# A change to a kernel

A Trainium2 kernel in Tile. Each change is traced through the code before it is run; then its result is given, and at the end why.

## The inputs

From the reference program:

~~~python
kernel_name = 'mk_gnn_ffn_d4_gnn_r16_cf23c2'
~~~

The reference program's inputs, by name, type and shape:

~~~text
x: float32 [625, 512]
src: int32 [10000]
dst: int32 [10000]
edge_weight: float32 [10000]
L0_gnn_W: float32 [512, 512]
L0_gnn_b: float32 [512]
L0_ffn_ln1_g: float32 [512]
L0_ffn_ln1_b: float32 [512]
L0_ffn_Wq: float32 [512, 512]
L0_ffn_bq: float32 [512]
L0_ffn_Wk: float32 [512, 512]
L0_ffn_bk: float32 [512]
L0_ffn_Wv: float32 [512, 512]
L0_ffn_bv: float32 [512]
L0_ffn_Wo: float32 [512, 512]
L0_ffn_bo: float32 [512]
L0_ffn_gate_W: float32 [512, 8]
L0_ffn_gate_b: float32 [8]
L0_ffn_W1: float32 [8, 512, 2048]
L0_ffn_b1: float32 [8, 2048]
L0_ffn_W2: float32 [8, 2048, 512]
L0_ffn_b2: float32 [8, 512]
L1_gnn_W: float32 [512, 512]
L1_gnn_b: float32 [512]
L1_ffn_ln_g: float32 [512]
L1_ffn_ln_b: float32 [512]
L1_ffn_wg_group: float32 [512, 4]
L1_ffn_wg_inner: float32 [4, 512, 8]
L1_ffn_W1: float32 [4, 8, 512, 128]
L1_ffn_b1: float32 [4, 8, 128]
L1_ffn_W2: float32 [4, 8, 128, 512]
L1_ffn_b2: float32 [4, 8, 512]
L1_ffn_gln_g: float32 [4, 512]
L1_ffn_gln_b: float32 [4, 512]
L2_gnn_gate_W: float32 [512, 4]
L2_gnn_gate_b: float32 [4]
L2_gnn_Wl: float32 [4, 2, 512, 512]
L2_gnn_bl: float32 [4, 2, 512]
L2_gnn_Wr: float32 [4, 2, 512, 512]
L2_ffn_W_ih: float32 [4, 2048, 512]
L2_ffn_W_hh: float32 [4, 2048, 512]
L2_ffn_b_ih: float32 [4, 2048]
L2_ffn_b_hh: float32 [4, 2048]
L2_ffn_W_sel: float32 [4, 1536]
L2_ffn_b_sel: float32 [4]
L3_gnn_W1: float32 [512, 1024]
L3_gnn_b1: float32 [1024]
L3_gnn_W2: float32 [1024, 512]
L3_gnn_b2: float32 [512]
L3_ffn_pos_w: float32 [512, 1, 3]
L3_ffn_pos_b: float32 [512]
L3_ffn_qkv_w: float32 [1536, 512]
L3_ffn_qkv_b: float32 [1536]
L3_ffn_wo_w: float32 [512, 512]
L3_ffn_wo_b: float32 [512]
~~~

## The kernel

This version passes the check below. Parts that the changes do not touch are left out, as marked.

~~~python
from contextlib import ExitStack
import concourse.bass as bass
import concourse.tile as tile
from concourse import mybir
from concourse.bass import ds
from concourse._compat import with_exitstack
F32 = mybir.dt.float32
F16 = mybir.dt.float16
BF16 = mybir.dt.bfloat16
I32 = mybir.dt.int32
U32 = mybir.dt.uint32
U16 = mybir.dt.uint16
AF = mybir.ActivationFunctionType
ALU = mybir.AluOpType
AX = mybir.AxisListType
ET = mybir.EngineType
PSUM = bass.MemoryType.PSUM
DRAM = bass.MemoryType.DRAM
N, D, P, NT = 625, 512, 125, 5
KC = D // 128
HALVES = ((0, 313), (313, 312))
# ... lines 22 to 30 left out
SLOTS = 128
RING = 6
# ... lines 33 to 35 left out
class Ctx:
    def __init__(self, tc, ins, out, stack):
        self.tc, self.nc, self.ins, self.out = tc, tc.nc, ins, out
# ... lines 39 to 41 left out
        self.dram = pool("scratch", 1, space=DRAM)
        self.stack = stack
        self.open_mid("right")
        part = self.keep.tile([128, 1], F32, name="part")
        nc.gpsimd.iota(part, pattern=[[0, 1]], base=0, channel_multiplier=1,
                       allow_small_or_imprecise_dtypes=True)
        self.ident = self.keep.tile([128, 128], F32, name="ident")
        nc.vector.tensor_scalar(self.ident, self.iota[:, :128], part, None, op0=ALU.is_equal)
        self.ones = self.keep.tile([128, 128], F32, name="ones")
# ... lines 51 to 57 left out
        self.weights = pool(self.outer, "weights", 3)
        self.small = pool(self.outer, "small", 2)
        mid = pool(self.inner, "mid", 1)
        self.iota = mid.tile([128, N], F32, name="iota")
        self.nc.gpsimd.iota(self.iota, pattern=[[1, N]], base=0, channel_multiplier=0,
                            allow_small_or_imprecise_dtypes=True)
        self.x = mid.tile([P, NT, D], F32, name="x")
    def weight(self, src, a, behind=None):
        t = self.weights.tile([128, 2048], F32, name="w")
        v = t.rearrange("p (a b) -> p a b", a=a)
        if behind is not None:
            self.nc.vector.tensor_copy(t[0:1, 0:1], behind)
        self.nc.sync.dma_start(v, src)
        return v
    def row_bcast(self, pool, src, n, name, bufs=None):
        t = pool.tile([128, n], F32, name=name, **({"bufs": bufs} if bufs else {}))
        self.nc.scalar.dma_start(t, bass.AP(tensor=src.tensor, offset=src.offset, ap=[[0, 128], [1, n]]))
        return t
    def columns(self, pool, ps, src, n, name):
        rows = self.small.tile([128, 128], F32, name="rows")
        self.nc.scalar.dma_start(rows[:n], src)
        return self.flip(pool, ps, rows, n, name)
    def flip(self, pool, ps, rows, n, name):
        pt = ps.tile([128, 512], F32, name="pt")
# ... lines 82 to 94 left out
    def seen(self, t):
        nc = self.nc
        if t == 0:
            self.norm = [self.small.tile([P, NT, n], F32, name="seen" + k) for k, n in (("mv", 2), ("r", 1))]
        mv, r = self.norm
        st = self.small.tile([P, 6], F32, name="seenst")
        v = self.small.tile([P, 1], F32, name="seenv")
        nc.vector.bn_stats(st, self.x[:, t])
        nc.vector.bn_aggr(mv[:, t], st)
        nc.vector.tensor_scalar_add(v, mv[:, t, 1:2], EPS)
        self.rsqrt(r[:, t], v, [P, 1])
    def normed(self, dst):
        mv, r = self.norm
        for t in range(NT):
            self.nc.vector.tensor_scalar(dst[:, t], self.x[:, t], mv[:, t, 0:1], r[:, t], op0=ALU.subtract, op1=ALU.mult)
    def layernorm(self, dst, src, g=None, b=None, st=None):
        nc = self.nc
        mv = self.small.tile([P, NT, 2], F32, name="ln_mv")
# ... lines 113 to 132 left out
            pt = ps.tile([128, 512], F32, name="pt")
# ... lines 134 to 137 left out
    def copy(self, turn, dst, src):
        if turn % 2:
            self.nc.scalar.copy(dst, src)
        else:
            self.nc.vector.tensor_copy(dst, src)
    def top8(self, values, n, pool):
        nc = self.nc
        mx = pool.tile([P, n, 8], F32, name="top_v")
        at = pool.tile([P, n, 8], U32, name="top_i")
        for i in range(n):
            nc.vector.max(mx[:, i], values[:, i])
            nc.vector.max_index(at[:, i], mx[:, i], values[:, i])
        atf = pool.tile([P, n, 8], F32, name="top_f")
        nc.vector.tensor_copy(atf, at)
        return mx, atf
    def one_hot(self, out, atf, i, weight, n):
        nc = self.nc
        cols = self.iota[:P, None, :8].to_broadcast([P, n, 8])
        nc.vector.tensor_tensor(out, cols, atf[:, :, i:i + 1].to_broadcast([P, n, 8]), ALU.is_equal)
        nc.vector.tensor_tensor(out, out, weight.to_broadcast([P, n, 8]), ALU.mult)
# ... lines 158 to 161 left out
    def by_parts(self, dst, src):
        for a, b in ((0, 112), (112, P)):
            self.nc.sync.dma_start(dst[a:b], src[a:b])
# ... lines 165 to 176 left out
    def linear(self, out, xT, t, w, start=True, stop=True):
# ... lines 178 to 181 left out
    def linear_T(self, out, xT, n0, w, wt, c, start=True, stop=True):
        k_n = wt.shape[1]
        for k in range(k_n):
            self.nc.tensor.matmul(out, wt[:, k, c * 128:(c + 1) * 128], xT[:, k, n0:n0 + w],
                                  start=start and k == 0, stop=stop and k == k_n - 1)
    def attention(self, qT, kT, v, wo, scale, topk, finish):
        nc, tc = self.nc, self.tc
        PAIRS = HEADS // 2
# ... lines 190 to 299 left out
def graph_and_L0_gnn(C):
    nc, tc, I = C.nc, C.tc, C.ins
    W0, W1 = 512, N - 512
    with ExitStack() as st:
        E = st.enter_context
        pool = E(tc.tile_pool(name="g", bufs=1))
        T = lambda shape, name, dtype=F32: pool.tile(shape, dtype, name=name)
# ... lines 307 to 313 left out
        iota = T([P, N], "iota16", F16)
# ... lines 315 to 322 left out
        key = T([P, 3, EC], "key")
# ... lines 324 to 330 left out
        slots = T([P, NT, 3, CAP], "slots")
# ... lines 332 to 335 left out
        parts = T([P, NT, 3, CAP], "parts")
        late = T([P, EC], "late")
# ... lines 338 to 369 left out
        count, weighted = T([P, NT, N], "count"), T([P, NT, N], "weighted")
# ... lines 371 to 373 left out
        bias = C.row_bcast(pool, I["L0_gnn_b"], D, "bias")
# ... lines 375 to 384 left out
        with ExitStack() as st2:
            hot = st2.enter_context(tc.tile_pool(name="g_hot", bufs=8))
            pse = st2.enter_context(tc.tile_pool(name="g_ps", bufs=2, space=PSUM))
# ... lines 388 to 417 left out
        number = nc.values_load(some, min_val=0, max_val=EDGES, skip_runtime_bounds_check_because="a number of edges")
        with tc.If(number > 0):
            with ExitStack() as st2:
                lpool = st2.enter_context(tc.tile_pool(name="g_late", bufs=1))
                hot = st2.enter_context(tc.tile_pool(name="g_hot", bufs=2))
                pse = st2.enter_context(tc.tile_pool(name="g_ps", bufs=1, space=PSUM))
# ... lines 424 to 450 left out
        ps = E(tc.tile_pool(name="g_ps2", bufs=3, space=PSUM))
        drow, inv, trow, srow = (T([P, N], k) for k in ("drow", "inv", "trow", "srow"))
        m, sym, m0 = (T([P, NT, N], k) for k in ("m", "sym", "m0"))
        xT = T([128, KC, N], "xT")
# ... lines 455 to 459 left out
            pr = ps.tile([128, 512], F32, name="pt")
# ... lines 461 to 480 left out
            pr = ps.tile([128, 512], F32, name="pt")
# ... lines 482 to 493 left out
            pt = ps.tile([128, 512], F32, name="pt")
# ... lines 495 to 498 left out
            ph = ps.tile([128, 512], F32, name="pt")
            C.linear(ph[:P], xT, t, w)
            nc.vector.tensor_add(h[:, t], ph[:P], bias[:P])
        C.stats = C.small.tile([P, NT, 6], F32, name="ln_st")
        def layer(t):
            po = ps.tile([128, 512], F32, name="pt")
# ... lines 505 to 512 left out
        for n0, w_ in HALVES:
# ... lines 514 to 531 left out
def L0_ffn(C):
    nc, tc, I = C.nc, C.tc, C.ins
    E8, FF = 8, 2048
    W = lambda name: I["L0_ffn_" + name]
    C.ahead = C.stack.enter_context(ExitStack())
    ahead = C.ahead.enter_context(tc.tile_pool(name="ahead", bufs=1))
    with ExitStack() as st:
        E = st.enter_context
        pool = E(tc.tile_pool(name="a", bufs=1))
        xn = pool.tile([P, NT, D], F32, name="xn")
        ring = E(tc.tile_pool(name="a_w", bufs=RING))
        parts = [(e, q, n) for e in range(E8) for q in range(4) for n in ("W1", "W2")]
        loaded = {}
        def load(upto):
            for key in parts[len(loaded):upto]:
                e, q, n = key
                src = W(n)[e, :, q * 512:(q + 1) * 512] if n == "W1" else W(n)[e, q * 512:(q + 1) * 512, :]
                w = ring.tile([128, KC, 512], F32, name="ring")
                nc.sync.dma_start(w, src.rearrange("(k p) n -> p k n", p=128))
                loaded[key] = w
        nodes = C.dram.tile([N, D], F32, name="nodes")
        made = C.dram.tile([E8 * SLOTS + N, D], F32, name="made")
        zero = pool.tile([128, D], F32, name="zero")
        nc.gpsimd.memset(zero, 0.0)
        load(RING)
        C.layernorm(xn, C.x, st=C.stats)
        t_tok = pool.tile([P, NT, D], F32, name="t_tok")
        with ExitStack() as st2:
            apool = st2.enter_context(tc.tile_pool(name="aa", bufs=1))
# ... lines 561 to 563 left out
            with tc.tile_pool(name="a_ps", bufs=2, space=PSUM) as ps:
                xT = apool.tile([128, KC, N], F32, name="xT")
                C.feature_major(ps, xT, xn)
                bo = C.row_bcast(pool, W("bo"), D, "bias", 2)
                for t in range(NT):
                    nc.gpsimd.tensor_add(xn[:, t], xn[:, t], bo[:P])
                for dst, w, b in ((qT, "Wq", "bq"), (kT, "Wk", "bk")):
                    wt = C.weight(W(w).rearrange("(k p) n -> p k n", p=128), KC)
                    col = C.columns(pool, ps, W(b).rearrange("(c p) -> c p", p=128), KC, "col_" + b)
                    for c in range(KC):
                        for n0, n in HALVES:
                            pq = ps.tile([128, 512], F32, name="pq")
                            C.linear_T(pq[:, :n], xT, n0, n, wt, c)
                            nc.scalar.activation(dst[:, c, n0:n0 + n], pq[:, :n], AF.Identity,
                                                 bias=col[:, c:c + 1])
                wt = C.weight(W("Wv").rearrange("(k p) n -> p k n", p=128), KC)
                bv = C.row_bcast(pool, W("bv"), D, "bias", 2)
                for t in range(NT):
                    pv = ps.tile([P, D], F32, name="pv")
                    C.linear(pv, xT, t, wt)
                    nc.vector.tensor_add(v[:, t], pv, bv[:P])
            wt = C.weight(W("Wo").rearrange("(k p) n -> p k n", p=128), KC)
            g = C.row_bcast(pool, W("ln1_g"), D, "ln_g")
            b = C.row_bcast(pool, W("ln1_b"), D, "ln_b")
            st_ = C.small.tile([P, NT, 6], F32, name="ln_st")
# ... lines 589 to 594 stand in the diff
                    nc.vector.tensor_add(part, part, out[half])
                nc.vector.bn_stats(st_[:, t], xn[:, t])
            C.attention(qT, kT, v, wt, 1.0 / 8.0, False, finish)
            C.layernorm(t_tok, xn, g, b, st_)
            for p0, p1 in ((0, 112), (112, P)):
                nc.sync.dma_start(nodes.rearrange("(t p) d -> p t d", p=P)[p0:p1], t_tok[p0:p1])
        tT = pool.tile([128, KC, N], F32, name="tT")
        sel = pool.tile([P, NT, E8], F32, name="sel")
        late = pool.tile([P, NT], F32, name="late")
        most = pool.tile([1, 1], I32, name="most")
        with ExitStack() as st2:
            E2 = st2.enter_context
            rpool = E2(tc.tile_pool(name="a_r", bufs=1))
            R = lambda shape, name: rpool.tile(shape, F32, name=name)
            beyond = R([P, NT], "beyond")
            nc.gpsimd.iota(beyond, pattern=[[P, NT]], base=E8 * SLOTS, channel_multiplier=1,
                           allow_small_or_imprecise_dtypes=True)
            place = R([128, E8], "place")
            nc.gpsimd.iota(place, pattern=[[SLOTS, E8]], base=0, channel_multiplier=1,
                           allow_small_or_imprecise_dtypes=True)
            before = R([P, P], "before")
            nc.vector.tensor_scalar(before, C.iota[:P, :P], place[:P, 0:1], None, op0=ALU.is_gt)
            to = rpool.tile([P, NT], U32, name="to")
            node, part = R([P, NT], "node"), R([P, NT], "part")
            ids = rpool.tile([P, NT, 2], BF16, name="ids")
            nc.gpsimd.iota(node, pattern=[[P, NT]], base=0, channel_multiplier=1,
                           allow_small_or_imprecise_dtypes=True)
# ... lines 622 to 627 left out
            slots = rpool.tile([P, E8 * SLOTS], F16, name="slots")
            nc.gpsimd.iota(slots, pattern=[[1, E8 * SLOTS]], base=0, channel_multiplier=0,
                           allow_small_or_imprecise_dtypes=True)
            G = rpool.tile([P, NT, E8 * SLOTS], BF16, name="G")
            who_f, who = R([SLOTS, E8], "who_f"), rpool.tile([SLOTS, E8], U32, name="who")
            xg = R([128, KC, E8 * SLOTS], "xg")
# ... lines 634 to 641 left out
                pg = ps.tile([P, NT, E8], F32, name="pg", bufs=1)
# ... lines 643 to 657 left out
                pn = ps.tile([P, 2, NT, E8], F32, name="pn", bufs=1)
# ... lines 659 to 674 left out
                pw = ps.tile([SLOTS, E8, 2], F32, name="pw", bufs=1)
# ... lines 676 to 680 left out
                at_e = [work.tile([SLOTS, D], F32, name="at_e", bufs=E8) for e in range(E8)]
# ... lines 682 to 684 left out
                top = pool.tile([1, 1], F32, name="top")
# ... lines 686 to 693 left out
                    pt = ps.tile([128, 512], F32, name="pt")
# ... lines 695 to 698 left out
                    pt = ps.tile([128, 512], F32, name="pt")
# ... lines 700 to 711 left out
            def first(e, q):
                load(parts.index((e, q, "W1")) + 1 + RING)
                w1 = loaded[e, q, "W1"]
                ph = ps_h.tile([128, 4, SLOTS], F32, name="ph")
                for c in range(4):
                    for k in range(KC):
                        nc.tensor.matmul(ph[:, c], w1[:, k, c * 128:(c + 1) * 128], xg[:, k, e * SLOTS:(e + 1) * SLOTS],
                                         start=k == 0, stop=k == KC - 1)
                hid = work.tile([128, 4, SLOTS], F32, name="hid")
                for c in range(4):
                    f = e * 16 + q * 4 + c
                    nc.scalar.activation(hid[:, c], ph[:, c], AF.Gelu_apprx_tanh, bias=b1[:, f:f + 1])
                state[e, q] = hid
            def second(e, q):
                load(parts.index((e, q, "W2")) + 1 + RING)
                hid, w2 = state[e, q], loaded[e, q, "W2"]
                if q == 0:
                    state[e] = ps_y.tile([128, D], F32, name="y")
                for c in range(4):
                    nc.tensor.matmul(state[e][:SLOTS], hid[:, c], w2[:, c, :], start=q == 0 and c == 0,
                                     stop=q == 3 and c == 3)
                if q == 3 and e == E8 - 1:
                    taken()
                if q == 3:
                    b2 = C.row_bcast(work, W("b2")[e], D, "b2")
                    ys = work.tile([128, D], F32, name="ys")
                    nc.vector.tensor_add(ys[:SLOTS], state[e][:SLOTS], b2[:SLOTS])
                    if e < E8 - 1:
                        nc.sync.dma_start(made[e * SLOTS:(e + 1) * SLOTS], ys[:SLOTS])
                    else:
                        state[e] = ys
            def take():
                for t in range(NT):
                    nc.gpsimd.indirect_dma_start(out=yt[:, t], out_offset=None, in_=made[:, :],
                                                 in_offset=bass.IndirectOffsetOnAxis(ap=to[:, t:t + 1], axis=0))
# ... lines 747 to 765 left out
        count = nc.values_load(most, min_val=0, max_val=N, skip_runtime_bounds_check_because="a number of nodes")
        with tc.If(count > SLOTS):
            L0_late(C, pool, tT, sel)
def L0_late(C, pool, tT, sel):
    nc, tc = C.nc, C.tc
    E8 = 8
    W = lambda name: C.ins["L0_ffn_" + name]
    with ExitStack() as st:
        E = st.enter_context
        pool = E(tc.tile_pool(name="al", bufs=1))
        out = pool.tile([P, NT, D], F32, name="out")
        with tc.tile_pool(name="al_ps", bufs=2, space=PSUM) as ps:
            selT = pool.tile([E8, NT, P], F32, name="selT")
            b2 = pool.tile([E8, D], F32, name="b2")
            nc.scalar.dma_start(b2, W("b2"))
            for t in range(NT):
                pt = ps.tile([128, 512], F32, name="pt")
                nc.tensor.transpose(pt[:E8, :P], sel[:, t], C.ident[:P, :P])
                nc.vector.tensor_copy(selT[:, t], pt[:E8, :P])
                po = ps.tile([P, D], F32, name="po")
# ... lines 786 to 788 left out
        hid_pool = E(tc.tile_pool(name="al_hid", bufs=2))
        ps_h = E(tc.tile_pool(name="al_ps_h", bufs=3, space=PSUM))
        ps_o = E(tc.tile_pool(name="al_ps_o", bufs=1, space=PSUM))
        for e in range(E8):
            acc = [ps_o.tile([P, D], F32, name=f"eo{t}") for t in range(NT)]
            for q in range(4):
                w1 = C.weight(W("W1")[e, :, q * 512:(q + 1) * 512].rearrange("(k p) n -> p k n", p=128), KC)
                w2 = C.weight(W("W2")[e, q * 512:(q + 1) * 512, :].rearrange("(k p) n -> p k n", p=128), KC)
                for c in range(4):
                    f = q * 4 + c
                    hid = hid_pool.tile([128, N], F32, name="hid")
                    for n0, n in HALVES:
                        ph = ps_h.tile([128, 512], F32, name="ph")
                        C.linear_T(ph[:, :n], tT, n0, n, w1, c)
                        nc.scalar.activation(hid[:, n0:n0 + n], ph[:, :n], AF.Gelu_apprx_tanh,
                                             bias=b1[:, e * 16 + f:e * 16 + f + 1])
# ... lines 805 to 812 left out
def L1_gnn(C):
    nc, tc, I = C.nc, C.tc, C.ins
    with ExitStack() as st:
        E = st.enter_context
        pool = E(tc.tile_pool(name="b", bufs=1))
        ps = E(tc.tile_pool(name="b_ps", bufs=2, space=PSUM))
        bias = C.row_bcast(pool, I["L1_gnn_b"], D, "bias")
        m = C.load_graph(pool, "weighted")
        xn = pool.tile([P, NT, D], F32, name="xn")
        C.layernorm(xn, C.x)
        xT = pool.tile([128, KC, N], F32, name="xT")
        C.feature_major(ps, xT, xn)
        w = C.w_next
        h = pool.tile([P, NT, D], F32, name="h")
        for t in range(NT):
            ph = ps.tile([P, D], F32, name="ph")
            C.linear(ph, xT, t, w)
            C.copy(t, h[:, t], ph)
        for t in range(NT):
            po = ps.tile([P, D], F32, name="ph")
            C.aggregate(po, m, t, h)
            y = pool.tile([P, D], F32, name="y", bufs=2)
            nc.vector.tensor_add(y, po, bias[:P])
            nc.vector.scalar_tensor_tensor(y, y, 0.0, xn[:, t], op0=ALU.max, op1=ALU.add)
            nc.vector.tensor_add(C.x[:, t], C.x[:, t], y)
            C.seen(t)
    C.ahead.close()
# ... lines 840 to 858 stand in the diff
            nc.scalar.dma_start(wg, W("wg_group").rearrange("(k p) g -> p k g", p=128))
            wi = pool.tile([128, KC, G, EX], F32, name="wi")
# ... lines 861 to 991 stand in the diff
    W = lambda name: I["L2_gnn_" + name]
    with ExitStack() as st:
        E = st.enter_context
        pool = E(tc.tile_pool(name="d", bufs=1))
        m = C.load_graph(pool, "mean")
        xn = pool.tile([P, NT, D], F32, name="xn")
        C.normed(xn)
        xT = pool.tile([128, KC, N], F32, name="xT")
        aT = pool.tile([128, KC, N], F32, name="aT")
        with tc.tile_pool(name="d_ps", bufs=2, space=PSUM) as ps:
            C.feature_major(ps, xT, xn)
            gw = pool.tile([128, KC, EX], F32, name="gw")
            nc.scalar.dma_start(gw, W("gate_W").rearrange("(k p) e -> p k e", p=128))
            gb = C.row_bcast(pool, W("gate_b"), EX, "gb")
            pg = ps.tile([P, NT, EX], F32, name="pg")
            for t in range(NT):
                C.linear(pg[:, t], xT, t, gw)
            pr = pool.tile([P, NT, 8], F32, name="probs")
            nc.vector.memset(pr, -1.0)
            p4 = pool.tile([P, NT, EX], F32, name="p4")
            nc.vector.tensor_tensor(p4, pg, gb[:P, None, :].to_broadcast([P, NT, EX]), ALU.add)
            mx = pool.tile([P, NT], F32, name="gmax")
            nc.vector.reduce_max(mx, p4, axis=AX.X)
# ... lines 1015 to 1019 left out
            tv, tf = C.top8(pr, NT, pool)
            gate = pool.tile([P, NT, 8], F32, name="gate")
            second = pool.tile([P, NT, 8], F32, name="second")
# ... lines 1023 to 1027 left out
        work = E(tc.tile_pool(name="d_work", bufs=2))
        ps_h = E(tc.tile_pool(name="d_ps_h", bufs=3, space=PSUM))
        ps_o = E(tc.tile_pool(name="d_ps_o", bufs=4, space=PSUM))
# ... lines 1031 to 1035 left out
                    ph = ps_h.tile([128, 512], F32, name="ph")
# ... lines 1037 to 1044 left out
                po = ps_o.tile([P, D], F32, name="po")
# ... lines 1046 to 1048 left out
                po = ps_o.tile([P, D], F32, name="po")
# ... lines 1050 to 1059 left out
def L2_ffn(C):
    nc, tc, I = C.nc, C.tc, C.ins
    S = 4
    W = lambda name: I["L2_ffn_" + name]
# ... lines 1064 to 1066 left out
    with ExitStack() as st:
        E = st.enter_context
# ... lines 1069 to 1086 left out
        with ExitStack() as st2:
            E2 = st2.enter_context
            p2 = E2(tc.tile_pool(name="e_in", bufs=1))
            x_1 = p2.tile([128, KC, N + 1], F32, name="xT")
# ... lines 1091 to 1115 left out
            pt = ps.tile([128, 512], F32, name="pt")
            nc.tensor.transpose(pt[:, :64], b[:, 0], C.ident[:64, :64])
            bias = p2.tile([128, 64], F32, name="bias")
# ... lines 1119 to 1127 left out
                pt = ps.tile([128, 512], F32, name="pt")
# ... lines 1129 to 1150 left out
                            pg = ps.tile([128, 512], F32, name="pg")
# ... lines 1152 to 1176 left out
        state = st1.enter_context(tc.tile_pool(name="e_state", bufs=1))
# ... lines 1178 to 1191 left out
def recurrence(C, pool, ps, wp, wo, wsel, gx, xs, hist):
# ... lines 1193 to 1223 left out
    nums = [getattr(v, "num", v) for v in sem.values()]
# ... lines 1225 to 1228 left out
    loaded = [nc.alloc_semaphore(f"lstm_dma{i}") for i in range(2)]
    free = [[nc.alloc_semaphore(f"lstm_free_{k}{i}") for k in ("dve", "act")] for i in range(2)]
    def fetch(b):
        return (nc.sync.dma_start(gxb[b % 2].rearrange("p a u c -> p a (u c)"),
                                  gx[:, :, :, b * STEPS * 4:(b + 1) * STEPS * 4].rearrange("s q p f -> p (s q) f")),
                nc.sync.dma_start(xsb[b % 2], xs[0:1, b * STEPS * ROW:((b + 1) * STEPS + 1) * ROW]))
    fetch(0)
    fetch(1)
    with tc.tile_critical():
        with nc.Block() as block:
            @block.sync
            def _(sync):
                for b in range(2, BLOCKS):
                    for f in free[b % 2]:
                        sync.wait_ge(f, b // 2)
                    for d in fetch(b):
                        d.then_inc(loaded[b % 2], 16)
            @block.gpsimd
            def _(pool):
                with pool.Fori(0, N):
# ... lines 1249 to 1251 left out
                    pool.sem_inc(sem["cl"])
# ... lines 1253 to 1255 left out
            def _(pe):
# ... lines 1257 to 1260 left out
                def logits():
# ... lines 1262 to 1270 left out
                    m.then_inc(sem["lg"])
# ... lines 1272 to 1287 left out
                def guessed(e):
# ... lines 1289 to 1295 left out
                    with body(f"rest{e}"):
                        turn(e, range(FIRST, 11))
                        pe.wait_ge(sem["cl"], 1).then_inc(sem["cl"], -1)
# ... lines 1299 to 1329 left out
            def _(act):
                for n in range(N):
                    b, u = divmod(n, STEPS)
                    if b >= 2 and u == 0:
                        act.wait_ge(loaded[b % 2], 32 * (b // 2))
                    act.wait_ge(sem["ga0"], 1).then_inc(sem["ga0"], -1)
                    act.copy(xrow[:, :S], xsb[b % 2][:, (u + 1) * ROW:(u + 1) * ROW + S]).then_inc(sem["x"])
# ... lines 1337 to 1346 left out
            def _(dve):
                wait = lambda k, n=1: dve.wait_ge(sem[k], n)
                def index():
                    wait("lg")
                    dve.max(mx, lg).then_inc(sem["mx"])
                    wait("mx")
                    dve.max_index(ix, mx, lg).then_inc(sem["ix"])
# ... lines 1354 to 1360 left out
                for b in range(BLOCKS):
                    if b >= 2:
                        dve.wait_ge(loaded[b % 2], 32 * (b // 2))
                    gxs = gxb[b % 2].rearrange("p (e g) u c -> p e g u c", e=S)
                    with dve.Fori(0, STEPS) as u:
# ... lines 1366 to 1381 left out
                        dve.reduce_sum(ga, col[:, :12, ::GAP], axis=AX.X).then_inc(sem["ga"])
                        wait("o")
                        dve.transpose(col[:, 12:, :32], po.rearrange("p (s r) -> p s r", r=32)).then_inc(sem["to"])
# ... lines 1385 to 1387 left out
                        wait("to")
                        dve.tensor_tensor(go, col[:, 12:, 0], col[:, 12:, 3 * GAP], ALU.add).then_inc(sem["ao"])
# ... lines 1390 to 1396 left out
                        dve.tensor_tensor(hT, th, so, ALU.mult).then_inc(sem["h"])
                        wait("h")
                        dve.tensor_tensor(r1, hT, upper[:, :, 0], ALU.subtract).then_inc(sem["r"])
                        wait("r")
                        dve.tensor_tensor(r2, r1, upper[:, :, GAP], ALU.subtract).then_inc(sem["hb"])
# ... lines 1402 to 1406 left out
        for k in list(sem.values()) + loaded + free[0] + free[1]:
            nc.gpsimd.sem_clear(k)
def L3_gnn(C):
    nc, tc, I = C.nc, C.tc, C.ins
    W = lambda name: I["L3_gnn_" + name]
# ... lines 1412 to 1540 left out
~~~

## The check

Each version is built for the chip and then run in the instruction-level simulator with its race detector on. The run must end, and the outputs must be finite and agree with the reference within bounds. A version can fail by a data race, a semaphore race, a deadlock, NaN or inf, wrong values, a read of memory that it has not written, or a refusal by the build. The simulator fills memory that was never written with NaN and refuses most reads of bytes that still belong to an earlier tile. Tile gives a tile its slot at its first write; tiles of one tag take their slots in the order in which the code first writes them, while other ready work may be reordered; a deadlock over slots is found when the kernel is built. The race detector takes semaphore waits and drains, with what follows from them, as order. Queue order serves between TensorE's matmuls and transposes, except in the row-tile case below; on another engine it does not order a compute instruction's write after an earlier compute instruction's read, whatever the distance. It also counts as data races, when nothing orders them, two engines on one PSUM bank and 32-partition quadrant, reads included; two matmuls from different row tiles of one tiling mode into one bank and quadrant; and two Pool instructions in which different Q7 cores both read or both write the same 16 partitions, the cores being counted from each operand's start partition. A wait on an engine's compute instruction covers its earlier compute instructions. Most reads of SBUF or PSUM bytes last written under another tensor's name are refused, padding included.

## Change 1, to the kernel above

~~~diff
--- before.py
+++ after.py
@@ -589,6 +589,10 @@
             for r in range((E8 - 1) * SLOTS, E8 * SLOTS + N, 128):
                 n = min(128, E8 * SLOTS + N - r)
                 nc.sync.dma_start(made[r:r + n], zero[:n])
+            C.made1 = C.dram.tile([4 * N + 32 * SLOTS, D], F32, name="made1")
+            for r in range(0, 4 * N, 128):
+                n = min(128, 4 * N - r)
+                nc.sync.dma_start(C.made1[r:r + n], zero[:n])
             def finish(t, out):
                 for half in range(2):
                     part = xn[:, t, half * 256:(half + 1) * 256]
@@ -840,19 +844,73 @@
 def L1_ffn(C):
     nc, tc, I = C.nc, C.tc, C.ins
     G, EX, NG = 4, 8, 5
+    ALL = G * EX
     W = lambda name: I["L1_ffn_" + name]
     with ExitStack() as st:
         E = st.enter_context
         pool = E(tc.tile_pool(name="c", bufs=1))
+        R = lambda shape, name: pool.tile(shape, F32, name=name)
+        ring = E(tc.tile_pool(name="c_w", bufs=RING))
+        parts = [(g, q, n) for g in range(G) for q in range(2) for n in ("W1", "W2")]
+        loaded = {}
+        def load(upto):
+            for key in parts[len(loaded):upto]:
+                g, q, n = key
+                w = ring.tile([128, 4, 512], F32, name="ring")
+                src = W(n)[g, 4 * q:4 * q + 4]
+                if n == "W1":
+                    nc.sync.dma_start(w, src.rearrange("e (p k) h -> p e (k h)", p=128))
+                else:
+                    nc.sync.dma_start(w, src.rearrange("e h d -> h e d"))
+                loaded[key] = w
+        nodes = C.dram.tile([N, D], F32, name="nodes1")
+        DENSE = G * N
+        made = C.made1
         xin = pool.tile([P, NT, D], F32, name="xin")
         C.normed(xin)
         z = pool.tile([P, NT, D], F32, name="z")
         C.layernorm(z, xin, C.row_bcast(pool, W("ln_g"), D, "ln_g"), C.row_bcast(pool, W("ln_b"), D, "ln_b"))
+        C.by_parts(nodes.rearrange("(t p) d -> p t d", p=P), z)
+        load(RING)
         zT = pool.tile([128, KC, N], F32, name="zT")
         lg = pool.tile([P, NT, NG, EX], F32, name="lg")
         nc.vector.memset(lg, FAR)
-        with tc.tile_pool(name="c_ps", bufs=2, space=PSUM) as ps:
-            xT = pool.tile([128, KC, N], F32, name="xT")
+        part, offs, beyond = R([128, 1], "part"), R([P, NT, G, 2], "offs"), R([P, 2, NT], "beyond")
+        small_iota = dict(allow_small_or_imprecise_dtypes=True)
+        nc.gpsimd.iota(part, pattern=[[0, 1]], base=0, channel_multiplier=1, **small_iota)
+        nc.gpsimd.iota(offs, pattern=[[0, NT], [EX, G], [0, 2]], base=0, channel_multiplier=0, **small_iota)
+        nc.gpsimd.iota(beyond, pattern=[[0, 2], [P, NT]], base=0, channel_multiplier=1, **small_iota)
+        ids, high = R([P, 2, NT], "ids"), R([P, NT], "high")
+        nc.vector.tensor_scalar(high, beyond[:, 0], 256.0, 256.0, op0=ALU.is_ge, op1=ALU.mult)
+        nc.vector.tensor_scalar(ids[:, 0], beyond[:, 0], 512.0, 256.0, op0=ALU.is_ge, op1=ALU.mult)
+        nc.vector.tensor_add(ids[:, 0], ids[:, 0], high)
+        nc.vector.tensor_sub(ids[:, 1], beyond[:, 0], ids[:, 0])
+        slots = pool.tile([P, SLOTS], F16, name="slots")
+        nc.gpsimd.iota(slots, pattern=[[1, SLOTS]], base=0, channel_multiplier=0, **small_iota)
+        before = R([P, P], "before")
+        nc.vector.tensor_scalar(before, C.iota[:P, :P], part[:P], None, op0=ALU.is_gt)
+        gT = pool.tile([128, N], F32, name="gT")
+        rb, gb = R([128, D], "rb"), R([128, D], "gb")
+        nc.gpsimd.memset(rb, 0.0)
+        nc.gpsimd.memset(gb, 0.0)
+        for j in range(2):
+            nc.scalar.dma_start(rb[32 * j:32 * j + 32], W("b2").rearrange("g e d -> (g e) d"))
+            nc.scalar.dma_start(rb[64 + 32 * j:64 + 32 * j + G], W("gln_g"))
+        nc.scalar.dma_start(gb[64 + G:64 + 2 * G], W("gln_b"))
+        who_f, who = R([SLOTS, ALL], "who_f"), pool.tile([SLOTS, ALL], U32, name="who")
+        to = pool.tile([P, 4, NT], U32, name="to")
+        most = pool.tile([1, 1], I32, name="most")
+        at_pool = E(tc.tile_pool(name="c_at", bufs=6))
+        fetched = {}
+        def fetch(e):
+            fetched[e] = at_pool.tile([SLOTS, D], F32, name="at_e")
+            nc.gpsimd.indirect_dma_start(out=fetched[e], out_offset=None, in_=nodes[:, :],
+                                         in_offset=bass.IndirectOffsetOnAxis(ap=who[:, e:e + 1], axis=0))
+        with tc.tile_pool(name="c_ps", bufs=2, space=PSUM) as ps, tc.tile_pool(name="c_x", bufs=1) as xpool:
+            R1 = lambda shape, name: xpool.tile(shape, F32, name=name)
+            wide = R1([P, NT, 4, 32], "wide")
+            nc.gpsimd.memset(wide, 0.0)
+            xT = xpool.tile([128, KC, N], F32, name="xT")
             C.feature_major(ps, xT, xin)
             C.feature_major(ps, zT, z)
             wg = pool.tile([128, KC, G], F32, name="wg")
@@ -861,131 +919,228 @@
             for g in range(G):
                 nc.scalar.dma_start(wi[:, :, g], W("wg_inner")[g].rearrange("(k p) e -> p k e", p=128))
             for t in range(NT):
-                pg = ps.tile([P, G], F32, name="pg")
+                pg = ps.tile([P, G], F32, name="pg", bufs=1)
                 C.linear(pg, xT, t, wg)
                 nc.vector.tensor_copy(lg[:, t, G, :G], pg)
-                pi = ps.tile([P, G * EX], F32, name="pi")
+                pi = ps.tile([P, G * EX], F32, name="pi", bufs=1)
                 C.linear(pi, zT, t, wi.rearrange("p k g e -> p k (g e)"))
                 nc.vector.tensor_copy(lg[:, t, :G].rearrange("p g e -> p (g e)"), pi)
-            b1 = C.columns(pool, ps, W("b1").rearrange("g e h -> (g e) h"), G * EX, "b1")
-        n = NT * NG
-        tv, tf = C.top8(lg.rearrange("p t g e -> p (t g) e"), n, pool)
-        s0 = pool.tile([P, n, 1], F32, name="s0")
-        s1 = pool.tile([P, n, 1], F32, name="s1")
-        nc.vector.tensor_sub(s1, tv[:, :, 1:2], tv[:, :, 0:1])
-        nc.scalar.activation(s1, s1, AF.Exp)
-        nc.vector.tensor_scalar_add(s0, s1, 1.0)
-        nc.vector.reciprocal(s0, s0)
-        nc.vector.tensor_mul(s1, s1, s0)
-        gate = pool.tile([P, n, EX], F32, name="gate")
-        second = pool.tile([P, n, EX], F32, name="second")
-        C.one_hot(gate, tf, 0, s0, n)
-        C.one_hot(second, tf, 1, s1, n)
-        nc.vector.tensor_add(gate, gate, second)
-        wide = pool.tile([P, NT, G, 32], F32, name="wide")
-        nc.vector.memset(wide, 0.0)
-        gate_v = gate.rearrange("p (t g) e -> p t g e", t=NT)
-        nc.vector.tensor_copy(wide[:, :, :, :EX], gate_v[:, :, :G])
-        nc.vector.tensor_copy(wide[:, :, :, EX], gate_v[:, :, G, :G])
-        gT = pool.tile([128, N], F32, name="gT")
-        b2 = pool.tile([128, D], F32, name="b2")
-        gb = pool.tile([128, D], F32, name="gb")
-        nc.gpsimd.memset(gb, 0.0)
-        for g in range(G):
-            nc.scalar.dma_start(b2[32 * g:32 * g + EX], W("b2")[g])
-            nc.scalar.dma_start(gb[32 * g + EX:32 * g + EX + 1], W("gln_b")[g:g + 1])
-        rows = E(tc.tile_pool(name="c_rows", bufs=2))
-        iw_pool = E(tc.tile_pool(name="c_iw", bufs=4))
-        hid_pool = E(tc.tile_pool(name="c_hid", bufs=3))
-        last_pool = E(tc.tile_pool(name="c_last", bufs=EX))
-        ps_h = E(tc.tile_pool(name="c_ps_h", bufs=3, space=PSUM))
-        state = {}
-        def first(g, ex):
-            if ex % 4 == 0:
-                w1 = C.weights.tile([128, 4, KC, 128], F32, name="w")
-                for e in range(4):
-                    nc.sync.dma_start(w1[:, e], W("W1")[g, ex + e].rearrange("(k p) h -> p k h", p=128))
-                w2 = C.weight(W("W2")[g, ex:ex + 4].rearrange("e h d -> h e d"), 4)
-                state["w"] = w1, w2
-            w1, w2 = state["w"]
-            hid = (last_pool if g == G - 1 else hid_pool).tile([128, N], F32, name="hid")
-            for n0, w in HALVES:
-                ph = ps_h.tile([128, 512], F32, name="ph")
-                C.linear_T(ph[:, :w], zT, n0, w, w1[:, ex % 4], 0)
-                nc.scalar.activation(hid[:, n0:n0 + w], ph[:, :w], AF.Relu,
-                                     bias=b1[:, g * EX + ex:g * EX + ex + 1])
-            state[g, ex] = hid, w2[:, ex % 4]
-        def weigh(g, ex):
-            iw = iw_pool.tile([128, N], F32, name="iw")
-            src = gates[32 * g + ex:32 * g + ex + 1, :]
-            nc.sync.dma_start(iw, bass.AP(tensor=src.tensor, offset=src.offset, ap=[[0, 128], [1, N]]))
-            hid, _ = state[g, ex]
-            for n0, w in HALVES:
-                nc.vector.tensor_mul(hid[:, n0:n0 + w], hid[:, n0:n0 + w], iw[:, n0:n0 + w])
-        first(0, 0)
-        first(0, 1)
-        gates = C.dram.tile([128, N], F32, name="gates")
-        with tc.tile_pool(name="c_ps1", bufs=2, space=PSUM) as ps:
+            b1 = C.columns(pool, ps, W("b1").rearrange("g e h -> (g e) h"), ALL, "b1")
+            n = NT * NG
+            tv, tf = C.top8(lg.rearrange("p t g e -> p (t g) e"), n, pool)
+            tf_g = tf.rearrange("p (t g) e -> p t g e", t=NT)
+            tf4 = tf_g[:, :, G]
+            gj, og = R([P, 2, NT], "gj"), R([P, 2, NT, G], "og")
+            nc.vector.tensor_tensor(gj[:, 0], tf4[:, :, 0], tf4[:, :, 1], ALU.min)
+            nc.vector.tensor_tensor(gj[:, 1], tf4[:, :, 0], tf4[:, :, 1], ALU.max)
+            nc.vector.tensor_tensor(og, C.iota[:P, None, None, :G].to_broadcast([P, 2, NT, G]),
+                                    gj[:, :, :, None].to_broadcast([P, 2, NT, G]), ALU.is_equal)
+            eid, prod = R([P, NT, G, 2], "eid"), R([P, 2, NT, G], "prod")
+            nc.vector.tensor_add(eid, tf_g[:, :, :G, :2], offs)
+            chosen, score, wj = R([P, 4, NT], "chosen"), R([P, 4, NT], "score"), R([P, 2, NT], "wj")
+            def pick(out, values):
+                nc.vector.tensor_tensor(prod, og, values[:, None].to_broadcast([P, 2, NT, G]), ALU.mult)
+                nc.vector.reduce_sum(out, prod, axis=AX.X)
+            for i in range(2):
+                pick(chosen[:, 2 * i:2 * i + 2], eid[:, :, :, i])
+            OH = R1([P, 4, NT, ALL], "OH")
+            wide4 = [P, 4, NT, ALL]
+            nc.vector.tensor_tensor(OH, C.iota[:P, None, None, :ALL].to_broadcast(wide4),
+                                    chosen[:, :, :, None].to_broadcast(wide4), ALU.is_equal)
+            ohs, rank, base = (R1([P, NT, ALL], k) for k in ("ohs", "rank", "base"))
+            nc.vector.reduce_sum(ohs, OH.rearrange("p c t e -> p t e c"), axis=AX.X)
+            pn = ps.tile([P, 2, NT, ALL], F32, name="pn", bufs=1)
+            nc.tensor.matmul(pn[:, 0], before, ohs, start=True, stop=True)
+            nc.tensor.matmul(pn[:, 1], C.ones[:P, :P], ohs, start=True, stop=True)
+            named = xpool.tile([P, 4, NT, 2, ALL], BF16, name="named")
+            for h in range(2):
+                nc.vector.tensor_tensor(named[:, :, :, h], OH, ids[:, None, h, :, None].to_broadcast(wide4), ALU.mult)
+            nc.vector.memset(base[:, 0], 0.0)
+            for t in range(1, NT):
+                nc.vector.tensor_add(base[:, t], base[:, t - 1], pn[:, 1, t - 1])
+            nc.vector.tensor_add(rank, base, pn[:, 0])
+            tmp, rk = R1(wide4, "tmp"), R1([P, 4, NT], "rk")
+            nc.vector.tensor_tensor(tmp, OH, rank[:, None].to_broadcast(wide4), ALU.mult)
+            nc.vector.reduce_sum(rk, tmp, axis=AX.X)
+            at = xpool.tile([P, 4, NT, SLOTS], BF16, name="at")
+            pw = ps.tile([SLOTS, 2, ALL], F32, name="pw", bufs=1)
+            for c in range(4):
+                for t in range(NT):
+                    nc.vector.tensor_scalar(at[:, c, t], slots, rk[:, c, t:t + 1], None, op0=ALU.is_equal)
+                    nc.tensor.matmul(pw.rearrange("s h e -> s (h e)"), at[:, c, t], named[:, c, t].rearrange("p h e -> p (h e)"),
+                                     start=(c, t) == (0, 0), stop=(c, t) == (3, NT - 1))
+            nc.vector.reduce_sum(who_f, pw.rearrange("s h e -> s e h"), axis=AX.X)
+            nc.vector.tensor_copy(who, who_f)
+            for e in range(6):
+                fetch(e)
+            top = R([1, 1], "top")
+            nc.vector.tensor_add(base[0:1, 0], base[0:1, NT - 1], pn[0:1, 1, NT - 1])
+            nc.vector.reduce_max(top, base[0:1, 0], axis=AX.X)
+            nc.vector.tensor_copy(most, top)
+            ss = R([P, n, 2], "ss")
+            s0, s1 = ss[:, :, 0:1], ss[:, :, 1:2]
+            nc.vector.tensor_sub(s1, tv[:, :, 1:2], tv[:, :, 0:1])
+            nc.scalar.activation(s1, s1, AF.Exp)
+            nc.vector.tensor_scalar_add(s0, s1, 1.0)
+            nc.vector.reciprocal(s0, s0)
+            nc.vector.tensor_mul(s1, s1, s0)
+            ss_g = ss.rearrange("p (t g) i -> p t g i", t=NT)
+            gate, second_ = R([P, NT, EX], "gate"), R([P, NT, EX], "second")
+            C.one_hot(gate, tf4, 0, ss_g[:, :, G, 0:1], NT)
+            C.one_hot(second_, tf4, 1, ss_g[:, :, G, 1:2], NT)
+            nc.vector.tensor_add(gate, gate, second_)
+            for i in range(2):
+                pick(score[:, 2 * i:2 * i + 2], ss_g[:, :, :G, i])
+            pick(wj, gate[:, :, :G])
+            nc.vector.tensor_tensor(tmp, OH, score[:, :, :, None].to_broadcast(wide4), ALU.mult)
+            for j in range(2):
+                nc.vector.tensor_add(wide[:, :, j], tmp[:, j], tmp[:, 2 + j])
+                nc.vector.tensor_copy(wide[:, :, 2 + j, :G], og[:, j])
+            nc.vector.tensor_copy(wide[:, :, 2, G:2 * G], gate[:, :, :G])
             for t in range(NT):
                 pt = ps.tile([128, 512], F32, name="pt")
                 nc.tensor.transpose(pt[:, :P], wide[:, t].rearrange("p g e -> p (g e)"), C.ident[:P, :P])
                 C.copy(t, gT[:, t * P:(t + 1) * P], pt[:, :P])
-            nc.sync.dma_start(gates, gT)
+            late, lj, slot = R([P, 4, NT], "late"), R([P, 2, NT], "lj"), R([P, 4, NT], "slot")
+            nc.vector.tensor_scalar(late, rk, float(SLOTS), None, op0=ALU.is_ge)
+            nc.vector.tensor_tensor(lj, late[:, :2], late[:, 2:], ALU.max)
+            nc.vector.tensor_scalar(slot, chosen, float(SLOTS), float(DENSE), op0=ALU.mult, op1=ALU.add)
+            nc.vector.tensor_add(slot, slot, rk)
+            nc.vector.scalar_tensor_tensor(beyond, gj, float(N), beyond, op0=ALU.mult, op1=ALU.add)
+            nc.vector.tensor_sub(beyond, beyond, slot[:, :2])
+            nc.vector.tensor_mul(beyond, beyond, lj)
+            nc.vector.tensor_add(slot[:, :2], slot[:, :2], beyond)
+            nc.vector.tensor_mul(late[:, 2:], slot[:, 2:], lj)
+            nc.vector.tensor_sub(slot[:, 2:], slot[:, 2:], late[:, 2:])
+            nc.vector.tensor_copy(to, slot)
+            nc.vector.tensor_tensor(score[:, :2], score[:, :2], lj, ALU.max)
+            nc.vector.tensor_mul(late[:, 2:], score[:, 2:], lj)
+            nc.vector.tensor_sub(score[:, 2:], score[:, 2:], late[:, 2:])
+        count = nc.values_load(most, min_val=0, max_val=N, skip_runtime_bounds_check_because="a number of nodes")
+        with tc.If(count > SLOTS):
+            L1_late(C, zT, tf_g, ss_g, b1, made)
+        work = E(tc.tile_pool(name="c_work", bufs=3))
+        ps_t = E(tc.tile_pool(name="c_ps_t", bufs=2, space=PSUM))
+        ps_h = E(tc.tile_pool(name="c_ps_h", bufs=2, space=PSUM))
+        ps_y = E(tc.tile_pool(name="c_ps_y", bufs=2, space=PSUM))
+        ps_g = E(tc.tile_pool(name="c_ps_g", bufs=2, space=PSUM))
+        zb = [work.tile([P, NT, D], F32, name=f"zb{j}", bufs=1) for j in range(2)]
+        for t in range(NT):
+            cols = slice(t * P, (t + 1) * P)
+            po = ps_g.tile([P, D], F32, name="pg")
+            nc.tensor.matmul(po, gT[64:64 + 2 * G, cols], gb[64:64 + 2 * G], start=True, stop=True)
+            nc.gpsimd.tensor_add(C.x[:, t], C.x[:, t], xin[:, t])
+            nc.vector.tensor_add(C.x[:, t], C.x[:, t], po)
+            for j in range(2):
+                po = ps_g.tile([P, D], F32, name="pg")
+                nc.tensor.matmul(po, gT[32 * j:32 * j + 32, cols], rb[32 * j:32 * j + 32], start=True, stop=True)
+                nc.vector.tensor_add(zb[j][:, t], z[:, t], po)
+        state = {}
+        def places(e):
+            pt = ps_t.tile([128, KC, SLOTS], F32, name="pt")
+            rows = fetched.pop(e).rearrange("s (p k) -> s k p", k=KC)
+            for k in range(KC):
+                nc.tensor.transpose(pt[:, k], rows[:, k], C.ident[:SLOTS, :SLOTS])
+            state[e] = work.tile([128, KC, SLOTS], F32, name="xg")
+            nc.scalar.copy(state[e], pt)
+            if e + 6 < ALL:
+                fetch(e + 6)
+        def first(e):
+            g, ex = divmod(e, EX)
+            load(parts.index((g, ex // 4, "W1")) + 1 + RING)
+            w1 = loaded[g, ex // 4, "W1"]
+            ph = ps_h.tile([128, SLOTS], F32, name="ph")
+            for k in range(KC):
+                nc.tensor.matmul(ph, w1[:, ex % 4, k * 128:(k + 1) * 128], state[e][:, k], start=k == 0, stop=k == KC - 1)
+            state[e] = work.tile([128, SLOTS], F32, name="hid")
+            nc.scalar.activation(state[e], ph, AF.Relu, bias=b1[:, e:e + 1])
+        def second(e):
+            g, ex = divmod(e, EX)
+            load(parts.index((g, ex // 4, "W2")) + 1 + RING)
+            y = ps_y.tile([128, D], F32, name="y")
+            nc.tensor.matmul(y[:SLOTS], state.pop(e), loaded[g, ex // 4, "W2"][:, ex % 4], start=True, stop=True)
+            ys = work.tile([128, D], F32, name="ys")
+            nc.vector.tensor_copy(ys[:SLOTS], y[:SLOTS])
+            nc.sync.dma_start(made[DENSE + e * SLOTS:DENSE + (e + 1) * SLOTS], ys[:SLOTS])
+        rows = {}
+        def take(j):
+            rows[j] = [work.tile([P, NT, D], F32, name=f"r{i}", bufs=1) for i in range(2)]
+            upto = DENSE + (ALL - EX * (1 - j)) * SLOTS
             for t in range(NT):
-                po = ps.tile([P, D], F32, name="po")
-                nc.tensor.matmul(po, gT[:, t * P:(t + 1) * P], gb, start=True, stop=True)
-                nc.gpsimd.tensor_add(C.x[:, t], C.x[:, t], xin[:, t])
-                nc.vector.tensor_add(C.x[:, t], C.x[:, t], po)
-        ps_o = E(tc.tile_pool(name="c_ps_o", bufs=1, space=PSUM))
-        gains = [C.row_bcast(rows, W("gln_g")[g], D, "gln_g", G) for g in range(G)]
-        def biases(g):
-            state[g] = [ps_o.tile([P, D], F32, name=f"acc{t}") for t in range(NT)]
-            for t in range(NT):
-                nc.tensor.matmul(state[g][t], gT[32 * g:32 * g + EX, t * P:(t + 1) * P],
-                                 b2[32 * g:32 * g + EX], start=True, stop=False)
-        def second(g, ex, t):
-            hid, w2 = state[g, ex]
-            nc.tensor.matmul(state[g][t], hid[:, t * P:(t + 1) * P], w2, start=False, stop=ex == EX - 1)
-        def norm(g, ts, moe):
+                for i in range(2):
+                    nc.gpsimd.indirect_dma_start(out=rows[j][i][:, t], out_offset=None, in_=made[:upto, :],
+                                                 in_offset=bass.IndirectOffsetOnAxis(ap=to[:, 2 * i + j, t:t + 1], axis=0))
+        def norm(j, ts):
             a, b = ts[0], ts[-1] + 1
             st_ = C.small.tile([P, NT, 6], F32, name="ln_st")
             mv = C.small.tile([P, NT, 2], F32, name="ln_mv")
+            moe = zb[j]
             for t in ts:
-                nc.vector.tensor_add(moe[:, t], state[g][t], z[:, t])
-            for t in ts:
+                for i in range(2):
+                    nc.vector.scalar_tensor_tensor(moe[:, t], rows[j][i][:, t], score[:, 2 * i + j, t:t + 1], moe[:, t], op0=ALU.mult, op1=ALU.add)
                 nc.vector.bn_stats(st_[:, t], moe[:, t])
                 nc.vector.bn_aggr(mv[:, t], st_[:, t])
             v = C.small.tile([P, NT], F32, name="ln_v")
             nc.vector.tensor_scalar_add(v[:, a:b], mv[:, a:b, 1], EPS)
             r = C.small.tile([P, NT], F32, name="ln_r")
             C.rsqrt(r[:, a:b], v[:, a:b], [P, b - a])
-            nc.vector.tensor_mul(r[:, a:b], r[:, a:b], wide[:, a:b, g, EX])
+            nc.vector.tensor_mul(r[:, a:b], r[:, a:b], wj[:, j, a:b])
             for t in ts:
-                nc.vector.scalar_tensor_tensor(moe[:, t], moe[:, t], mv[:, t, 0:1], gains[g][:P], op0=ALU.subtract, op1=ALU.mult)
+                gain = ps_g.tile([P, D], F32, name="pg")
+                k = 64 + 32 * j
+                nc.tensor.matmul(gain, gT[k:k + G, t * P:(t + 1) * P], rb[k:k + G], start=True, stop=True)
+                nc.vector.scalar_tensor_tensor(moe[:, t], moe[:, t], mv[:, t, 0:1], gain, op0=ALU.subtract, op1=ALU.mult)
                 nc.vector.scalar_tensor_tensor(C.x[:, t], moe[:, t], r[:, t:t + 1], C.x[:, t], op0=ALU.mult, op1=ALU.add)
-        steps = [(g, ex) for g in range(G) for ex in range(EX)]
-        everything = list(range(NT))
-        for i, (g, ex) in enumerate(steps):
-            if i > 1:
-                first(g, ex)
-            weigh(g, ex)
-            if not i:
-                continue
-            g, ex = steps[i - 1]
-            if g < G - 1:
-                if ex == 0:
-                    biases(g)
-                for t in everything:
-                    second(g, ex, t)
-                if ex == EX - 1:
-                    norm(g, everything, rows.tile([P, NT, D], F32, name="moe"))
-        biases(G - 1)
-        moe = rows.tile([P, NT, D], F32, name="moe")
-        for t in everything:
+        places(0)
+        for e in range(ALL + 1):
+            if e + 1 < ALL:
+                places(e + 1)
+            if e < ALL:
+                first(e)
+            if e:
+                second(e - 1)
+            if e == ALL - EX + 1:
+                take(0)
+            if e == ALL - 2:
+                norm(0, range(NT))
+        take(1)
+        for ts in ((0, 1), (2, 3), (4,)):
+            norm(1, ts)
+            for t in ts:
+                C.seen(t)
+def L1_late(C, zT, tf, ss, b1, made):
+    nc, tc = C.nc, C.tc
+    G, EX = 4, 8
+    W = lambda name: C.ins["L1_ffn_" + name]
+    with ExitStack() as st:
+        E = st.enter_context
+        pool = E(tc.tile_pool(name="cl", bufs=1))
+        gate = pool.tile([P, NT, G, EX], F32, name="gate")
+        second = pool.tile([P, NT, G, EX], F32, name="second")
+        for t in range(NT):
+            for i, out in enumerate((gate, second)):
+                C.one_hot(out[:, t], tf[:, t, :G], i, ss[:, t, :G, i:i + 1], G)
+        nc.vector.tensor_add(gate, gate, second)
+        ps_h = E(tc.tile_pool(name="cl_ps_h", bufs=2, space=PSUM))
+        ps_o = E(tc.tile_pool(name="cl_ps_o", bufs=2, space=PSUM))
+        out = pool.tile([P, NT, D], F32, name="out")
+        for g in range(G):
+            nc.vector.memset(out, 0.0)
             for ex in range(EX):
-                second(G - 1, ex, t)
-            norm(G - 1, [t], moe)
-            C.seen(t)
+                w1 = pool.tile([128, KC, 128], F32, name="w1", bufs=2)
+                nc.sync.dma_start(w1, W("W1")[g, ex].rearrange("(k p) h -> p k h", p=128))
+                w2 = pool.tile([128, D], F32, name="w2", bufs=2)
+                nc.sync.dma_start(w2, W("W2")[g, ex])
+                hid = pool.tile([128, N], F32, name="hid", bufs=2)
+                for n0, w in HALVES:
+                    ph = ps_h.tile([128, 512], F32, name="ph")
+                    C.linear_T(ph[:, :w], zT, n0, w, w1, 0)
+                    nc.scalar.activation(hid[:, n0:n0 + w], ph[:, :w], AF.Relu, bias=b1[:, g * EX + ex:g * EX + ex + 1])
+                for t in range(NT):
+                    po = ps_o.tile([P, D], F32, name="po")
+                    nc.tensor.matmul(po, hid[:, t * P:(t + 1) * P], w2, start=True, stop=True)
+                    nc.vector.scalar_tensor_tensor(out[:, t], po, gate[:, t, g, ex:ex + 1], out[:, t], op0=ALU.mult, op1=ALU.add)
+            C.by_parts(made[g * N:(g + 1) * N].rearrange("(t p) d -> p t d", p=P), out)
 def L2_gnn(C):
     nc, tc, I = C.nc, C.tc, C.ins
     EX = 4
~~~

### Trace

1. The diff in order.
   - L0_ffn: DRAM tile `C.made1` [6596, 512], with rows 0..2499 zeroed from `zero`.
   - L1_ffn head: ring `c_w` (6 × 8 KiB), 16 weight `parts`, DRAM `nodes1`.
   - Constants: `part`, `offs`, `beyond`, `ids`, `slots`, `before`, `rb`, `gb`. Also `at_pool` (6) and `fetch`.
   - Routing in `c_ps`/`c_x`: `pg`, `pi`, `pn`, `pw` at bufs=1; `OH`, `rank`, `who`, `most`, `wide`, `gT`, `to`, `score`.
   - `tc.If(count > SLOTS)` calls the new `L1_late`.
   - New `work`, `ps_t`, `ps_h`, `ps_y`, `ps_g`; `places`, `first`, `second`, `take`, `norm`. The dense loop, `weigh`, and the `gates` tensor are removed.

2. `made1` coverage. The zero loop runs r=0, 128, ..., 2432, the last with n=68, so 2500 rows. `second` writes `made[DENSE + e * SLOTS:...]` for e=0..31, rows 2500..6595. Does `take(0)` read an unwritten row? It follows `second(24)`, and `upto` = 2500 + 24·128 = 5572, the end of expert 23. `gj[:, 0]` is the smaller of two groups, hence at most 2 and experts at most 23. `take(1)` follows `second(31)`. Every row in either slice has a writer under the name `made1`.

3. Rank and slot. `before[p,q]` is q>p, so `pn[:, 0]` counts earlier partitions and `pn[:, 1]` the whole tile. `base` for t=0 is 0, for t=2 the sum of tiles 0 and 1, for t=4 of tiles 0..3. `pn` is 2·5·32·4 = 1280 B, one bank. Its second `start=True` clears bits but leaves data, as the Trainium skill's PSUM page states, and the first group has already ended. One token's four choices name different experts, so each (expert, rank) is unique. `pw` has one start at (0,0) and one stop at (3,4). Ids split as 0/256/512 plus a remainder below 256, exact in BF16. Unfilled slots give id 0, a valid row. Closed.

4. Late tokens. With `lj`=1, `slot[:, :2]` becomes g·625 + t·125 + p, below 2500; `slot[:, 2:]` becomes 0, and the scores become 1 and 0. Row 0 is finite (zero or dense), so 0·row is 0. With `lj`=0 both ranks are below 128. `L1_late` stores the weighted sum without b2, and `wide` took b2's weights through `tmp` before `score` was altered. When the branch is skipped no row has rank 128 or above, since `most` is the largest total. Values agree either way.

5. Gate transposes. `wide` is zeroed, then blocks 0 and 1 take expert scores, block 2 takes `og[:, 0]` plus gates at 4..7, and block 3 takes `og[:, 1]`. So `gT` rows 0..31 and 32..63 meet b2 in `rb`; 64..67 and 96..99 meet `gln_g`; 68..71 meet `gln_b` in `gb`, whose rows 64..67 are zero. `rb` and `gb` are fully memset before their DMAs, so no row of those operands is unwritten.

6. Weight layout. W1 uses `"e (p k) h -> p e (k h)"`, so slice k at partition p is row 4p+k. `places` uses `"s (p k) -> s k p"`, so transposed block k at partition p is column 4p+k. The contractions match. W2 is [h, e, d], read at `ex % 4`. `L1_late` pairs its `(k p)` W1 with `zT`, also k-major. Matching.

7. PSUM. `c_ps`: pt 2, pg 1, pi 1, pn 1, pw 1 = 6 banks, closed before the If. Late: 4. Main: 2+2+2+2 = 8. Row tiles at 0, 32, 64 and 96 share tag `pg`: could two write one bank unordered? Tile t=0 writes row 64 to bank A, row 0 to B, row 32 to A. The third needs A's slot, released by the VectorE add that reads the first. The PE write → VectorE read → PE write chain orders them. In `norm`, each gain is likewise read by `scalar_tensor_tensor` before reuse. No instruction takes two PSUM inputs, and GpSimd's only add reads `C.x` and `xin`, both SBUF.

8. Can ring slots deadlock? `first(0)` loads part 6 into the slot of part 0, which `first(1..3)` still read. Suppose SP holds there. `first(3)` needs `hid(0)` freed by `second(0)`'s matmul, and y slots freed by copies into ys(0) and ys(1); ys has 3 buffers, so no SP store is needed. Middle, expert 4q: part i+7 waits for `second(4q+3)`, which needs y(4q+1) copied, hence ys(4q-2) stored, a store queued earlier. Part i+8 is queued before the store of ys(4q+3) and waits for `first(4q+7)`. That needs `second(4q+4)` and `second(4q+5)`; the latter needs copy(4q+3), which needs store(4q), queued before part i+8. At the end 16 parts exhaust the list. `at_e` reuse: `fetch(e+6)` follows the transposes of e, on the GpSimd queue. No cycle.

9. `r0`, `r1` at bufs=1. `take(1)` rewrites them after `norm(0)`, emitted at e=30, so the slot is released before the second first write. Last trip e=32: only `second(31)`. `norm(1)` runs over (0,1), (2,3), (4,), each followed by `seen`. `rows` inside `places` is a local and leaves the dictionary alone.

10. Operands. `og`, `OH` and the slice `named[:, :, :, h]` are partition plus three free dims; strides are element steps in a partition. `ids[:, None, h, :, None]` gives [P,1,5,1], broadcast legally. `pick` broadcasts [P,5,4] over j. The skill's GPSIMD page warns that Q7 cores are not ordered across partitions; every new Pool compute op starts at partition 0, so each core keeps its 16. Legal.

11. Space. Ring 49152; `at_e` 12288; `work` 20480+6144+1536+6144+20480 = 54784; `c` about 48000; weights 24576; x and iota 12740. That is about 201500, against about 212992 usable. The small and keep pools are partly in omitted lines, so the full total cannot be formed; the visible ones add a few KiB. `c_x` (about 27 KiB) and the late pool (about 25 KiB) close before `work` opens, so neither adds to the peak. `ahead` closes in L1_gnn. It appears to fit, with a narrow margin.

12. Weighing. The riskiest new access is the indirect read `made[:upto, :]` in `take(0)`, closed by `upto` ending at expert 23 while `second(24)` is already issued. No data, order or slot fault emerged; the remaining doubt is SBUF space. The forecast is a pass.

Verdict before the run: it passes the check (chance of passing: 77 in 100).

### Result

The version passed the check. It also gave the right result on a Trainium2 chip.

## Why change 1 passed

A near version was refused by the build:

~~~text
ValueError: Not enough space for pool "c_x" with 9.78125 kb per partition, max_allocated=0 in MemoryType.SB. There was 6.3125 kb per partition left
  Pool allocated at kernel.py:907
  line 1688, in kernel: kernel_body(tc, ins, out)
~~~

From that version to this one (the hunks that bear on the fault; 5 others are left out):

~~~diff
--- before.py
+++ after.py
@@ -847,5 +851,5 @@
         pool = E(tc.tile_pool(name="c", bufs=1))
         R = lambda shape, name: pool.tile(shape, F32, name=name)
-        ring = E(tc.tile_pool(name="c_w", bufs=5))
+        ring = E(tc.tile_pool(name="c_w", bufs=RING))
         parts = [(g, q, n) for g in range(G) for q in range(2) for n in ("W1", "W2")]
         loaded = {}
@@ -886,6 +890,4 @@
         before = R([P, P], "before")
         nc.vector.tensor_scalar(before, C.iota[:P, :P], part[:P], None, op0=ALU.is_gt)
-        wide = pool.tile([P, NT, 4, 32], F32, name="wide")
-        nc.gpsimd.memset(wide, 0.0)
         gT = pool.tile([128, N], F32, name="gT")
         rb, gb = R([128, D], "rb"), R([128, D], "gb")
@@ -906,4 +908,7 @@
                                          in_offset=bass.IndirectOffsetOnAxis(ap=who[:, e:e + 1], axis=0))
         with tc.tile_pool(name="c_ps", bufs=2, space=PSUM) as ps, tc.tile_pool(name="c_x", bufs=1) as xpool:
+            R1 = lambda shape, name: xpool.tile(shape, F32, name=name)
+            wide = R1([P, NT, 4, 32], "wide")
+            nc.gpsimd.memset(wide, 0.0)
             xT = xpool.tile([128, KC, N], F32, name="xT")
             C.feature_major(ps, xT, xin)
@@ -939,14 +944,14 @@
             for i in range(2):
                 pick(chosen[:, 2 * i:2 * i + 2], eid[:, :, :, i])
-            OH = R([P, 4, NT, ALL], "OH")
+            OH = R1([P, 4, NT, ALL], "OH")
             wide4 = [P, 4, NT, ALL]
             nc.vector.tensor_tensor(OH, C.iota[:P, None, None, :ALL].to_broadcast(wide4),
                                     chosen[:, :, :, None].to_broadcast(wide4), ALU.is_equal)
-            ohs, rank, base = (R([P, NT, ALL], k) for k in ("ohs", "rank", "base"))
+            ohs, rank, base = (R1([P, NT, ALL], k) for k in ("ohs", "rank", "base"))
             nc.vector.reduce_sum(ohs, OH.rearrange("p c t e -> p t e c"), axis=AX.X)
             pn = ps.tile([P, 2, NT, ALL], F32, name="pn", bufs=1)
             nc.tensor.matmul(pn[:, 0], before, ohs, start=True, stop=True)
             nc.tensor.matmul(pn[:, 1], C.ones[:P, :P], ohs, start=True, stop=True)
-            named = pool.tile([P, 4, NT, 2, ALL], BF16, name="named")
+            named = xpool.tile([P, 4, NT, 2, ALL], BF16, name="named")
             for h in range(2):
                 nc.vector.tensor_tensor(named[:, :, :, h], OH, ids[:, None, h, :, None].to_broadcast(wide4), ALU.mult)
@@ -955,8 +960,8 @@
                 nc.vector.tensor_add(base[:, t], base[:, t - 1], pn[:, 1, t - 1])
             nc.vector.tensor_add(rank, base, pn[:, 0])
-            tmp, rk = R(wide4, "tmp"), R([P, 4, NT], "rk")
+            tmp, rk = R1(wide4, "tmp"), R1([P, 4, NT], "rk")
             nc.vector.tensor_tensor(tmp, OH, rank[:, None].to_broadcast(wide4), ALU.mult)
             nc.vector.reduce_sum(rk, tmp, axis=AX.X)
-            at = pool.tile([P, 4, NT, SLOTS], BF16, name="at")
+            at = xpool.tile([P, 4, NT, SLOTS], BF16, name="at")
             pw = ps.tile([SLOTS, 2, ALL], F32, name="pw", bufs=1)
             for c in range(4):
@@ -1020,5 +1025,5 @@
         ps_y = E(tc.tile_pool(name="c_ps_y", bufs=2, space=PSUM))
         ps_g = E(tc.tile_pool(name="c_ps_g", bufs=2, space=PSUM))
-        zb = [R([P, NT, D], f"zb{j}") for j in range(2)]
+        zb = [work.tile([P, NT, D], F32, name=f"zb{j}", bufs=1) for j in range(2)]
         for t in range(NT):
             cols = slice(t * P, (t + 1) * P)
@@ -1060,5 +1065,5 @@
         rows = {}
         def take(j):
-            rows[j] = [R([P, NT, D], f"r{i}") for i in range(2)]
+            rows[j] = [work.tile([P, NT, D], F32, name=f"r{i}", bufs=1) for i in range(2)]
             upto = DENSE + (ALL - EX * (1 - j)) * SLOTS
             for t in range(NT):
~~~

The tightest place is SBUF space, and what holds it is where the tiles live. The rule comes from the message: a pool must fit in what the open pools leave per partition.

In the near version pool `c`, open for all of `L1_ffn`, also held `wide`, `OH`, `ohs`, `rank`, `base`, `named`, `tmp`, `rk`, `at`, `zb0`, `zb1`, `r0`, `r1`. In bytes, with `rk` padded to 96, that is 17376 + 40960 = 58336, or 56.97 KiB. Its `c_x` held only `xT`: 10000 bytes, padded to 10016, the message's 9.78125 kb, against 6.3125 left.

Here `R1` and `xpool.tile` put the routing tiles into `c_x`, and `zb` and `r` come from `work.tile(..., bufs=1)`. The sixth ring slot costs 8 KiB, so about 6.3125 + 56.97 - 8 = 55.28 KiB is left when `c_x` opens. `c_x` needs about 26.75 KiB and closes when its `with` ends; `work`, opened afterwards, needs 54784 bytes, 53.5 KiB. Both fit because they never coexist; `work` clears by about 1.8 KiB (computed from the message, not printed by a run).

The trace in hindsight. The forecast was right. Step 11 decided it: `c_x` closes before `work` opens, and its sums recount (54784; about 201500). It could not form the total because the small and keep pools are partly left out; the near message supplies the margin, about 1.8 KiB, and the result settles that doubt.

Step 8 has one false step: "first(3) needs hid(0) freed by second(0)'s matmul, and y slots freed". The y part is wrong: only `second(0)` and `second(1)` precede `first(3)` on TensorE, and `ps_y` has two buffers, so no y slot must be freed. Its no-cycle finding stands.

Step 12 ranked the indirect read as riskiest, ahead of space, though it kept space as the remaining doubt.

To carry over. When a rewrite adds many tiles to a pool open for the whole function, add up the pools open at each moment, and check that tiles needed in only one phase come from a pool that closes before the next phase's pool opens.
